# A change to a kernel

A Trainium2 kernel in Tile. Each change is traced through the code before it is run; then its result is given, and at the end why.

## The inputs

From the reference program:

~~~python
kernel_name = 'mk_conv_seq_d2_conv_nchw64_00641c'
def setup_inputs(seed: int = 0):
    np.random.seed(seed)
    _w = jnp.asarray
    def _rec_inputs():
        import jax
        import jax.numpy as jnp
        _gk = jax.random.key(seed)
        x = -0.0005207 + 1.001 * jax.random.normal(jax.random.fold_in(_gk, 1), (8, 64, 64, 64), jnp.float32)
        return x
    x = _rec_inputs()
    def _L0_conv_setup():
        import jax, jax.numpy as jnp
        import numpy as np
        B, C, H, W = (8, 64, 64, 64)
        C8 = C // 8
        key = jax.random.key(seed)
        ks = jax.random.split(key, 4)
        x = jax.random.normal(ks[0], (B, C, H, W), dtype=jnp.float32)
        Wf = jax.random.normal(ks[1], (C8, C), dtype=jnp.float32) * (1.0 / np.sqrt(C))
        Wg = jax.random.normal(ks[2], (C8, C), dtype=jnp.float32) * (1.0 / np.sqrt(C))
        Wh = jax.random.normal(ks[3], (C, C), dtype=jnp.float32) * (1.0 / np.sqrt(C))
        bf = jnp.zeros((C8,), dtype=jnp.float32)
        bg = jnp.zeros((C8,), dtype=jnp.float32)
        bh = jnp.zeros((C,), dtype=jnp.float32)
        return {'x': x, 'Wf': Wf, 'bf': bf, 'Wg': Wg, 'bg': bg, 'Wh': Wh, 'bh': bh}
    _L0_conv_all = _L0_conv_setup()
    _L0_conv_in = {k: v for k, v in _L0_conv_all.items() if k in ('Wf', 'bf', 'Wg', 'bg', 'Wh', 'bh', )}
    del _L0_conv_all
    def _L1_conv_setup():
        import jax, jax.numpy as jnp
        import numpy as np
        GROUPS = 8
        EPS = 1e-05
        def group_norm(x, gamma, beta):
            b, c, h, w = x.shape
            xg = x.reshape(b, GROUPS, c // GROUPS, h, w)
            mu = jnp.mean(xg, axis=(2, 3, 4), keepdims=True)
            var = jnp.mean((xg - mu) ** 2, axis=(2, 3, 4), keepdims=True)
            xn = ((xg - mu) * jax.lax.rsqrt(var + EPS)).reshape(b, c, h, w)
            return xn * gamma[None, :, None, None] + beta[None, :, None, None]
        key = jax.random.key(seed)
        ks = jax.random.split(key, 4)
        b, c, h, w = (4, 64, 64, 64)
        x = jax.random.normal(ks[0], (b, c, h, w), dtype=jnp.float32)
        gamma = jnp.ones((c,), dtype=jnp.float32)
        beta = jnp.zeros((c,), dtype=jnp.float32)
        w_qkv = jax.random.normal(ks[1], (3 * c, c), dtype=jnp.float32) * (1.0 / np.sqrt(c))
        b_qkv = jnp.zeros((3 * c,), dtype=jnp.float32)
        w_proj = jax.random.normal(ks[2], (c, c), dtype=jnp.float32) * (1.0 / np.sqrt(c))
        b_proj = jnp.zeros((c,), dtype=jnp.float32)
        return {'x': x, 'gamma': gamma, 'beta': beta, 'w_qkv': w_qkv, 'b_qkv': b_qkv, 'w_proj': w_proj, 'b_proj': b_proj}
    _L1_conv_all = _L1_conv_setup()
    _L1_conv_in = {k: v for k, v in _L1_conv_all.items() if k in ('gamma', 'beta', 'w_qkv', 'b_qkv', 'w_proj', 'b_proj', )}
    del _L1_conv_all
    return {
        "x": x,
        "L0_conv_Wf": _L0_conv_in["Wf"],
        "L0_conv_bf": _L0_conv_in["bf"],
        "L0_conv_Wg": _L0_conv_in["Wg"],
        "L0_conv_bg": _L0_conv_in["bg"],
        "L0_conv_Wh": _L0_conv_in["Wh"],
        "L0_conv_bh": _L0_conv_in["bh"],
        "L1_conv_gamma": _L1_conv_in["gamma"],
        "L1_conv_beta": _L1_conv_in["beta"],
        "L1_conv_w_qkv": _L1_conv_in["w_qkv"],
        "L1_conv_b_qkv": _L1_conv_in["b_qkv"],
        "L1_conv_w_proj": _L1_conv_in["w_proj"],
        "L1_conv_b_proj": _L1_conv_in["b_proj"],
    }
~~~

## The kernel

This version passes the check below. Parts that the changes do not touch are left out, as marked.

~~~python
from contextlib import ExitStack
import concourse.bass as bass
import concourse.tile as tile
from concourse import mybir
from concourse.bass import ds, ts
from concourse.masks import make_identity
from concourse._compat import with_exitstack
F32 = mybir.dt.float32
F32R = mybir.dt.float32r
I32 = mybir.dt.int32
AF = mybir.ActivationFunctionType
ALU = mybir.AluOpType
AX = mybir.AxisListType
PSUM = bass.MemoryType.PSUM
GROUPS = 8
EPS = 1e-5
CW = 512
P = 128
# ... lines 19 to 23 left out
def kernel_body(
    ctx: ExitStack,
    tc: tile.TileContext,
    x: bass.AP,
    WfT: bass.AP,
    bf: bass.AP,
    WgT: bass.AP,
    bg: bass.AP,
    WhT: bass.AP,
    bh: bass.AP,
    gamma: bass.AP,
    beta: bass.AP,
    WqkvT: bass.AP,
    bqkv: bass.AP,
    WpT: bass.AP,
    bp: bass.AP,
    out: bass.AP,
):
    nc = tc.nc
    args = (x, WfT, bf, WgT, bg, WhT, bh, gamma, beta, WqkvT, bqkv, WpT, bp, out)
    flag = ctx.enter_context(tc.tile_pool(name="flag", bufs=1))
    n_bad = flag.tile([1, 1], I32, name="n_bad")
    fast_path(tc, n_bad, *args)
    reg = nc.values_load(n_bad[0:1, 0:1], min_val=0, max_val=2 * P)
    with tc.If(reg > 0):
        general_path(tc, *args)
@with_exitstack
def fast_path(
    ctx, tc, n_bad, x, WfT, bf, WgT, bg, WhT, bh, gamma, beta, WqkvT, bqkv, WpT, bp, out
):
    nc = tc.nc
    B, C, N = x.shape
    C8 = WfT.shape[1]
    NH = N // 2
    NC = NH // CW
    NT = NH // P
    TPC = CW // P
    GS = C // GROUPS
    const = ctx.enter_context(tc.tile_pool(name="const", bufs=1))
    xpool = ctx.enter_context(tc.tile_pool(name="xpool", bufs=3))
    proj = ctx.enter_context(tc.tile_pool(name="proj", bufs=1))
    ppool = ctx.enter_context(tc.tile_pool(name="ppool", bufs=6))
# ... lines 66 to 73 stand in the diff
        if tensor_last is not None:
            tc.add_manual_dep(
                made.ins,
                tensor_last.name,
                mybir.DependencyInfo(mybir.DependencyClass.NoSync, mybir.DependencyReason.DATA),
                reason="order",
            )
        tensor_last = made.ins
    def matmul(*args, **kwargs):
        in_order(nc.tensor.matmul(*args, **kwargs))
    x_tiles = {}
    def load_x(b):
        t = xpool.tile([P, NH], F32, tag="x", name=f"x_{b}")
        for k in range(2):
            for h in range(2):
                nc.sync.dma_start(
                    t[ts(h, C), ts(k, NH // 2)], x[b, :, ds(h * NH + k * (NH // 2), NH // 2)]
                )
        x_tiles[b] = t
    def both(name, src):
        t = const.tile([P, 1], F32, name=name)
        for h in range(2):
            nc.gpsimd.dma_start(t[ts(h, C), :], column(src))
        return t
    def twice(name, src):
        t = const.tile([P, C], F32, name=name)
        for h in range(2):
            nc.gpsimd.dma_start(t[ts(h, C), :], src)
        return t
    load_x(0)
    w1 = const.tile([P, 2, C8], F32, name="w1")
    fgb = const.tile([P, 1], F32, name="fgb")
    for h in range(2):
        for i, (w, bias) in enumerate(((WfT, bf), (WgT, bg))):
            nc.scalar.dma_start(w1[ts(h, C), i, :], w)
            nc.gpsimd.dma_start(
                fgb[ts(2 * h + i, 4 * C8), :], bias.unsqueeze(0).broadcast_to([4, C8])
            )
    wfg = const.tile([P, 2, 4, C8], F32, name="wfg")
    nc.vector.tensor_copy(wfg, w1.unsqueeze(2).broadcast_to([P, 2, 4, C8]))
    wfg = wfg.rearrange("p i s c -> p (i s c)")
    lane, low = const.tile([P, 1], I32, name="lane"), const.tile([P, 1], I32, name="low")
# ... lines 116 to 127 left out
    ident = const.tile([P, P], F32, name="ident")
    make_identity(nc, ident)
    ones = const.tile([P, C], F32, name="ones")
    nc.vector.memset(ones, 1.0)
    gavg = const.tile([P, 2, GROUPS, GS], F32, name="gavg")
    nc.gpsimd.memset(gavg, 0.5 / GS)
    for h in range(2):
        for half in range(2):
            rows = gavg[ts(half, C), h, :, :]
            nc.gpsimd.affine_select(
                out=rows, in_=rows, compare_op=ALU.is_ge, fill=0.0,
                base=0, pattern=[[-GS, GROUPS], [0, GS]], channel_multiplier=1,
            )
            nc.gpsimd.affine_select(
                out=rows, in_=rows, compare_op=ALU.is_ge, fill=0.0,
                base=GS - 1, pattern=[[GS, GROUPS], [0, GS]], channel_multiplier=-1,
            )
    gavg = gavg.rearrange("p h g s -> p (h g s)")
    QP = 2 * CW // P
    stash = const.tile([P, (2 * B * NC - 1) * QP], F32, name="stash")
    recips = [dram.tile([P, QP], F32, name=f"recips_{i}") for i in range(2 * B * NC)]
    k1 = {}
    def layer1_constants():
        wqk = const.tile([P, 2, C], F32, name="wqk")
        for h in range(2):
            nc.gpsimd.dma_start(
                wqk[ts(h, C), :, :], WqkvT[:, 0 : 2 * C].rearrange("m (i c) -> m i c", i=2)
            )
        wp = twice("wp", WpT)
        wv = const.tile([C, C], F32, name="wv")
        nc.gpsimd.dma_start(wv, WqkvT[:, 2 * C : 3 * C])
        qkb = const.tile([P, 2], F32, name="qkb")
        for h in range(2):
            for i in range(2):
                nc.gpsimd.dma_start(
                    qkb[ts(h, C), i : i + 1], column(bqkv[ds(C if i != h else 0, C)])
                )
        vb = both("vb", bqkv[2 * C : 3 * C])
        pb = both("pb", bp)
        gam = both("gam", gamma)
        bet = both("bet", beta)
        wvt = const.tile([C, 2, C], F32, name="wvt")
# ... lines 170 to 188 stand in the diff
                    matmul(
                        t2[rows, h, i : i + 1], wqk[rows, i ^ h, :], bet[rows, :],
                        start=True, stop=True,
                    )
                matmul(t2[rows, h, 2:3], wvp[rows, :], bet[rows, :], start=True, stop=False)
                matmul(t2[rows, h, 2:3], wp[rows, :], vb[rows, :], start=False, stop=True)
            for h in range(2):
                rows = ts(h, C)
                nc.vector.tensor_add(qkb[rows, :], t2[rows, h, 0:2], qkb[rows, :])
                nc.vector.tensor_add(pb[rows, :], t2[rows, h, 2:3], pb[rows, :])
        return [transposed, product, biases]
    class Attention:
        def __init__(self, b):
            self.b, self.name = b, f"l{self.kind}_{b}"
        def own(self, dtype):
# ... lines 204 to 210 stand in the diff
                        matmul(
                            ps[ts(m, C), h, ts(t, C)], src[ts(h, C), ds(t * P + m * C, C)],
                            w[ts(h, C), :], start=True, stop=True,
                        )
            self.copy_values(
                self.vt[:, :, ts(c, TPC), :],
                ps[:, :, 0 : TPC * C].rearrange("k p (t c) -> k p t c", c=C),
# ... lines 218 to 237 stand in the diff
                        what = esum[:, i, h, :] if self.kind == 0 else esum[:, 0, h, ts(i, width)]
                        matmul(
                            z[row : row + 32, 0:width], ones[:, 0:32], what,
                            start=True, stop=True, tile_position=(0, row),
                        )
                nc.scalar.copy(zs, z[:, 0:width])
                for h in range(2):
                    for i in range(2):
# ... lines 246 to 264 stand in the diff
                result()
                bounds(r, 1)
            def result():
                nc.vector.tensor_mul(raw, raw, r)
                self.residual(raw, c)
            if index == 2 * B * NC - 1:
                return (at_once,)
            return sums, reciprocals, result
    class Layer0(Attention):
        kind = 0
# ... lines 275 to 281 stand in the diff
                    fg = self.own(F32R)
                else:
                    fg = proj.tile([P, 2, NH], F32R, tag="fg", name=f"fg_{self.name}")
                    self.vt = proj.tile([P, 2, NT, C], F32, tag="vt", name=f"vt_{self.name}")
                self.f, self.g = fg[:, 0, :], fg[:, 1, :]
                self.st = small.tile(
# ... lines 288 to 294 stand in the diff
                    lambda c=c: self.values(x_tiles[self.b][:, ts(c, CW)], wh, c),
                    True,
                )
                for c in range(NC)
            ]
# ... lines 300 to 306 stand in the diff
                        ps[ts(j, C), h, :], wfg[ts(h, C), :], xt[ts(h, C), ts(2 * k + j, CW)],
                        start=True, stop=True,
                    )
            full = work.tile([P, 2, CW], F32, tag="full", bufs=1, name=f"full_{n}")
            nc.scalar.activation(full, ps, AF.Identity, bias=fgb)
            high = work.tile([P, 2, CW], F32R, tag="high", bufs=1, name=f"high_{n}")
            nc.vector.tensor_copy(high, full)
            split = high
            nc.vector.scalar_tensor_tensor(
                split, high.bitcast(F32), lowmask, full, op0=ALU.mult, op1=ALU.add
            )
            for j in range(2):
                cols = ts(2 * k + j, CW)
                for h in range(2):
                    for p in range(2):
                        rows = ts(2 * h + p, 32)
                        for i, (dst, half) in enumerate(((self.f, h), (self.g, p))):
                            self.sent = nc.sync.dma_start(
# ... lines 325 to 337 stand in the diff
                    acc[0][ts(h, C), :], self.vt[:, p, t, :], e[:, h, :], start=start, stop=stop
                )
        def total(self, raw, acc):
            nc.scalar.copy(raw, acc[0])
        def residual(self, o, c):
            xc = x_tiles[self.b][:, ts(c, CW)]
            nc.vector.scalar_tensor_tensor(xc, o, hb, xc, op0=ALU.add, op1=ALU.add)
            nc.vector.bn_stats(self.st[:, c, :], xc)
    class Layer1(Attention):
        kind = 1
# ... lines 348 to 354 stand in the diff
        def before(self):
            n = self.name
            xns = {}
            mv = small.tile([P, nc.vector.BN_AGGR_DIM], F32, tag="mv", name=f"mv_{n}")
            mu = small.tile([P, 1], F32, tag="mu", name=f"mu_{n}")
            v = small.tile([P, 1], F32, tag="v", name=f"v_{n}")
            self.mu, self.a = mu, small.tile([P, 1], F32, tag="a", name=f"a_{n}")
# ... lines 362 to 375 stand in the diff
                guess = small.tile([P, 1], I32, tag="guess", name=f"guess_{n}")
                nc.vector.tensor_single_scalar(
                    guess, ve.bitcast(I32), 1, op=ALU.logical_shift_right
                )
                nc.vector.tensor_scalar(
                    guess, guess, -1.0, float(0x5F3759DF), op0=ALU.mult, op1=ALU.add
                )
                y = guess.bitcast(F32)
                w = small.tile([P, 1], F32, tag="w", name=f"w_{n}")
                for i in range(4):
                    nc.vector.scalar_tensor_tensor(w, y, y, ve, op0=ALU.mult, op1=ALU.mult)
                    nc.vector.tensor_scalar(w, w, -0.5, 1.5, op0=ALU.mult, op1=ALU.add)
# ... lines 388 to 394 stand in the diff
                )
            def begin():
                self.parts = self.own(F32)
                self.project(0, xns[0])
            at = [16, 20, 24]
            units = [(at[0], channels, False), (at[1], means, True), (at[2], deviations, True)]
            for c in range(NC):
                s = 30 + 8 * c
                units += [
                    (s - 3, lambda c=c: normal(c), False),
                    (s, begin if c == 0 else lambda c=c: self.project(c, xns[c]), True),
                    (s + 2, lambda c=c: self.values(xns[c], k1["wvp"], c), True),
# ... lines 407 to 413 stand in the diff
                        ps[ts(h ^ i, C), h, :], k1["wqk"][ts(h, C), i, :], xn[ts(h, C), :],
                        start=True, stop=True,
                    )
            cols = ts(c, CW)
            for h in range(2):
                nc.scalar.activation(
                    self.parts[:, h, cols], ps[:, h, :], AF.Identity,
                    bias=k1["qkb"][:, h : h + 1],
                )
                nc.sync.dma_start(
                    self.parts[ts(h, C), 2, cols], self.parts[ts(1 - h, C), h, cols]
                )
        def scores(self, ps, t, p, c):
            for m in range(2):
                for h in range(2):
                    matmul(
                        ps[ts(m, C), h, :],
                        self.parts[ts(h, C), 2 if p == h else 1 - h, ds(t * P + m * C, C)],
                        self.parts[ts(h, C), h, ts(c, CW)], start=True, stop=True,
                    )
        def weigh(self, acc, e, t, p, start, stop):
            for m in range(2):
                for h in range(2):
                    matmul(
                        acc[m][ts(h, C), :], self.vt[ts(m, C), p, t, :], e[ts(m, C), h, :],
                        start=start, stop=stop,
                    )
        def total(self, raw, acc):
            nc.vector.tensor_copy(raw, acc[0])
            return nc.vector.tensor_add(raw, acc[1], raw)
        def residual(self, o, c):
            nc.vector.scalar_tensor_tensor(
                o, o, k1["pb"], x_tiles[self.b][:, ts(c, CW)], op0=ALU.add, op1=ALU.add
            )
            for h in range(2):
                nc.sync.dma_start(out[self.b, :, ds(h * NH + c * CW, CW)], o[ts(h, C), :])
            if c == NC - 1 and self.b + 3 < B:
                load_x(self.b + 3)
    layers0 = [Layer0(b) for b in range(B)]
    layers1 = [Layer1(b, lambda b=b: layers0[b].st) for b in range(B)]
    order = [layers0[0]]
    for b in range(1, B):
        order += [layers0[b], layers1[b - 1]]
    order.append(layers1[B - 1])
# ... lines 458 to 470 stand in the diff
                later.remove(u)
                taken = taken or u[3]
        return due, taken
    for _, u, _ in layers0[0].before():
        u()
    makes = layer1_constants()
    with tc.issue_after(layers0[0].sent.ins):
        for b in (1, 2):
            load_x(b)
    for i, u in enumerate(makes):
        at_step(NT + 2 + 2 * i, u)
    for i, at in enumerate(order):
        if i > 0:
            where = max(k for k in range(i) if order[k].kind == 1 or k == min(i, 2) - 1)
            for s, u, buffer in at.before():
                at_step(where * NC * NT + s, u, buffer)
    ready = []
    acc = esum = first = None
    def weigh(i, j, e, now):
        nonlocal acc, esum, first
        at, c = seq[i]
# ... lines 492 to 500 stand in the diff
            return
        if t == 0:
            first = e
# ... lines 504 to 554 stand in the diff
        )
        least = small.tile([P, 1], F32, tag="least", name=f"least_{i}")
        nc.vector.tensor_reduce(least, ok, axis=AX.X, op=ALU.min)
        nc.vector.tensor_scalar(bad[:, i : i + 1], least, -1.0, 1.0, op0=ALU.mult, op1=ALU.add)
    bounds(stash, 0)
    while later:
        later.pop(0)[2]()
    matmul(bad_ps, bad[:, 0:1], ones[:, 0:1], start=True, stop=False)
    matmul(bad_ps, bad[:, 1:2], ones[:, 0:1], start=False, stop=True)
    nc.vector.tensor_copy(n_bad, bad_ps)
@with_exitstack
def general_path(
    ctx, tc, x, WfT, bf, WgT, bg, WhT, bh, gamma, beta, WqkvT, bqkv, WpT, bp, out
):
    nc = tc.nc
    B, C, N = x.shape
    C8 = WfT.shape[1]
    NT = N // P
    NC = N // CW
    GS = C // GROUPS
    NR = 4
    NH = N // 2
    const = ctx.enter_context(tc.tile_pool(name="g_const", bufs=1))
    xpool = ctx.enter_context(tc.tile_pool(name="g_xpool", bufs=1))
    ppool = ctx.enter_context(tc.tile_pool(name="g_ppool", bufs=3))
    work = ctx.enter_context(tc.tile_pool(name="g_work", bufs=2))
    small = ctx.enter_context(tc.tile_pool(name="g_small", bufs=2))
    ps_s = ctx.enter_context(tc.tile_pool(name="g_ps_s", bufs=3, space=PSUM))
    ps_a = ctx.enter_context(tc.tile_pool(name="g_ps_a", bufs=2, space=PSUM))
    wf = const.tile([C, P], F32, name="wf")
    wg = const.tile([C, P], F32, name="wg")
    fb = const.tile([P, 1], F32, name="fb")
    gb = const.tile([P, 1], F32, name="gb")
    for t in (wf, wg, fb, gb):
        nc.vector.memset(t, 0.0)
    for r in range(NR):
        nc.gpsimd.affine_select(
            out=gb, in_=gb, compare_op=ALU.not_equal, fill=1.0,
            base=-(32 * r + C8), pattern=[[0, 1]], channel_multiplier=1,
        )
    for r in range(NR):
        nc.sync.dma_start(wf[:, ds(32 * r, C8)], WfT)
# ... lines 597 to 638 left out
    t0 = ps_s.tile([P, 2, CW], F32, tag="s", name="pbe_ps")
    nc.tensor.matmul(t0[:C, 0, 0:1], wp, vb, start=True, stop=True)
    nc.vector.tensor_add(pbe, t0[:C, 0, 0:1], pb)
# ... lines 642 to 649 left out
    for i in range(2):
        t = const.tile([P, NT, P], F32, name=f"vt_{i}")
        nc.gpsimd.memset(t[:, :, C:P], 1.0)
        vts.append(t)
    def values_t(vt, src, w, c, name):
        ps = ps_s.tile([P, 2, CW], F32, tag="s", name=name)
# ... lines 656 to 661 left out
    def shift_rows(mx, rows, name):
        negm = small.tile([P, NT], F32, tag="negm", name=f"negm_{name}")
        nc.vector.tensor_reduce(negm, mx, axis=AX.X, op=ALU.max, negate=True)
        ps = ps_s.tile([P, 2, CW], F32, tag="s", name=f"negm_ps_{name}")
        nc.tensor.transpose(ps[:NT, 0, 0:P], negm, ident)
        row = small.tile([NT, P], F32, tag="negr", name=f"negr_{name}")
        nc.vector.tensor_copy(row, ps[:NT, 0, 0:P])
        for r in rows:
            nc.sync.dma_start(r.rearrange("o (t p) -> o t p", p=P), row)
    def normalised(acc, name):
        rden = work.tile([C, CW], F32, tag="rden", name=f"rden_{name}")
        nc.vector.reciprocal(rden, acc[C:P, :])
        o = work.tile([C, CW], F32, tag="o", name=f"o_{name}")
        nc.vector.tensor_mul(o, acc[0:C, :], rden)
        return o
    class Layer0:
        kind = 0
        scale = 1.0
        def __init__(self, xt, vt):
            self.x, self.vt, self.name = xt, vt, "g0"
            self.chunks = [0, 2, 4, 6, 1, 3, 5, 7]
            self.keys = [
                ((2 * h) * (NT // NR) + t, (2 * h + 1) * (NT // NR) + t)
                for t in range(NT // NR)
                for h in range(NR // 2)
            ]
        def before(self):
            self.mx = small.tile([P, NT, NC // 2], F32, tag="mx", name=f"mx_{self.name}")
            yield from (lambda c=c: self.project(c) for c in range(NC))
            yield from (
                lambda i=i, k=k: self.piece(i, k) for i in range(NT) for k in range(NC // 2)
            )
            rows = [f_sb[ds(32 * r + C8, 1), :] for r in range(NR)]
            yield lambda: shift_rows(self.mx, rows, self.name)
        def project(self, c):
            xc = self.x[:, ts(c, CW)]
            ps = ps_s.tile([P, 2, CW], F32, tag="s", name=f"fg_{self.name}_{c}")
# ... lines 699 to 705 left out
            values_t(self.vt, xc, wh, c, f"h_{self.name}_{c}")
        def piece(self, i, k):
            ps = ps_s.tile([P, 2, CW], F32, tag="s", name=f"p1_{self.name}_{i}_{k}")
            for h in range(2):
                c = self.chunks[2 * k + h]
                rows = ds(32 * (c // 2), C8)
                nc.tensor.matmul(
                    ps[:, h, :], f_sb[rows, ts(i, P)], g_sb[rows, ts(c % 2, CW)],
# ... lines 714 to 716 left out
        def scores(self, ps_ap, j, ib):
            r, t = divmod(j, NT // NR)
            rows = ds(32 * r, C8 + 1)
            nc.tensor.matmul(
                ps_ap, g_sb[rows, ts(t, P)], f_sb[rows, ts(ib, CW)], start=True, stop=True
            )
        def finish(self, acc, ib):
            o = normalised(acc, f"{self.name}_{ib}")
            xc = self.x[:, ts(ib, CW)]
            nc.vector.scalar_tensor_tensor(xc, o, hb, xc, op0=ALU.add, op1=ALU.add)
            return None
    class Layer1:
        kind = 1
        scale = C**-0.5
        keys = [(2 * p, 2 * p + 1) for p in range(NT // 2)]
        def __init__(self, xt, vt, out):
            self.x, self.vt, self.out, self.name = xt, vt, out, "g1"
        def before(self):
            self.mx = small.tile([P, NT, NC // 2], F32, tag="mx", name=f"mx_{self.name}")
            yield self.statistics
            yield from (lambda c=c: self.project(c) for c in range(NC))
            yield from (
                lambda i=i, k=k: self.piece(i, k) for i in range(NT) for k in range(NC // 2)
            )
            yield lambda: shift_rows(self.mx, [q_sb[C : C + 1, :]], self.name)
        def statistics(self):
            n = self.name
            xt = self.x
            st = small.tile([C, NC, nc.vector.BN_STATS_DIM], F32, tag="st", name=f"st_{n}")
            for c in range(NC):
                nc.vector.bn_stats(st[:, c, :], xt[:, ts(c, CW)])
            mv = small.tile([C, nc.vector.BN_AGGR_DIM], F32, tag="mv", name=f"mv_{n}")
            nc.vector.bn_aggr(mv, st)
            ps = ps_s.tile([P, 2, CW], F32, tag="s", name=f"gn_{n}")
            nc.tensor.matmul(ps[:C, 0, 0:1], gavg, mv[:, 0:1], start=True, stop=True)
            self.mu = small.tile([C, 1], F32, tag="mu", name=f"mu_{n}")
            nc.vector.tensor_copy(self.mu, ps[:C, 0, 0:1])
            d = small.tile([C, 1], F32, tag="d", name=f"d_{n}")
            nc.vector.tensor_sub(d, mv[:, 0:1], self.mu)
            v = small.tile([C, 1], F32, tag="v", name=f"v_{n}")
            nc.vector.scalar_tensor_tensor(v, d, d, mv[:, 1:2], op0=ALU.mult, op1=ALU.add)
            nc.tensor.matmul(ps[:C, 1, 0:1], gavg, v, start=True, stop=True)
            sd = small.tile([C, 1], F32, tag="sd", name=f"sd_{n}")
            nc.vector.tensor_scalar_add(sd, ps[:C, 1, 0:1], EPS)
            nc.scalar.activation(sd, sd, AF.Sqrt)
            rs = small.tile([C, 1], F32, tag="rs", name=f"rs_{n}")
            nc.vector.reciprocal(rs, sd)
            self.a = small.tile([C, 1], F32, tag="a", name=f"a_{n}")
            nc.vector.tensor_mul(self.a, rs, gam)
        def project(self, c):
            n = f"{self.name}_{c}"
            xn = work.tile([C, CW], F32, tag="xn", name=f"xn_{n}")
            nc.vector.tensor_scalar(
                xn, self.x[:, ts(c, CW)], self.mu, self.a,
                op0=ALU.subtract, op1=ALU.mult,
            )
            nc.vector.tensor_scalar_add(xn, xn, bet)
            ps = ps_s.tile([P, 2, CW], F32, tag="s", name=f"qk_{n}")
            nc.tensor.matmul(ps[:, 0, :], wq, xn, start=True, stop=True)
            nc.tensor.matmul(ps[:, 1, :], wk, xn, start=True, stop=True)
# ... lines 777 to 783 left out
            if c >= NC // 2:
                nc.vector.tensor_scalar_add(
                    k_hi[C:P, ts(c - NC // 2, CW)], ps[C:P, 1, :], kb[C:P, :]
                )
            values_t(self.vt, xn, wv, c, f"v_{n}")
        def piece(self, i, k):
            ps = ps_s.tile([P, 2, CW], F32, tag="s", name=f"p1_{self.name}_{i}_{k}")
# ... lines 791 to 797 left out
        def scores(self, ps_ap, j, ib):
            nc.tensor.matmul(
                ps_ap, k_sb[:, ts(j, P)], q_sb[:, ts(ib, CW)], start=True, stop=True
            )
        def finish(self, acc, ib):
            o = normalised(acc, f"{self.name}_{ib}")
            def projection():
                n = f"{self.name}_{ib}"
                ps = ps_s.tile([P, 2, CW], F32, tag="s", name=f"pr_{n}")
                nc.tensor.matmul(ps[:C, 0, :], wp, o, start=True, stop=True)
                y = work.tile([C, CW], F32, tag="y", name=f"y_{n}")
                nc.vector.scalar_tensor_tensor(
                    y, ps[:C, 0, :], pbe, self.x[:, ts(ib, CW)],
                    op0=ALU.add, op1=ALU.add,
                )
                nc.sync.dma_start(self.out[:, ts(ib, CW)], y)
            return projection
    def pass_two(at):
        late = None
        ready = None
        acc = None
        def weigh(ib, p, e):
            nonlocal acc, late
            if p == 0:
                acc = ps_a.tile([P, CW], F32, tag="a", name=f"acc_{at.name}_{ib}")
            last = len(at.keys) - 1
            for h in range(2):
                nc.tensor.matmul(
                    acc, at.vt[:, at.keys[p][h], :], e[:, h, :],
                    start=(p == 0 and h == 0), stop=(p == last and h == 1),
                )
            if p == last:
                late = at.finish(acc, ib)
        for s in range(NC * len(at.keys)):
            ib, p = divmod(s, len(at.keys))
            ps = ps_s.tile([P, 2, CW], F32, tag="s", name=f"p2_{at.name}_{s}")
            for h in range(2):
                at.scores(ps[:, h, :], at.keys[p][h], ib)
            e = ppool.tile([P, 2, CW], F32, tag="e", name=f"e_{at.name}_{s}")
            nc.scalar.activation(e, ps, AF.Exp, scale=at.scale)
            if ready is not None:
                weigh(*ready)
            ready = (ib, p, e)
            if late is not None and p == 5:
                late()
                late = None
        weigh(*ready)
        if late is not None:
            late()
    with tc.For_i(0, B) as b:
        xt = xpool.tile([C, N], F32, tag="x", name="g_x")
        nc.sync.dma_start(xt, x[ds(b, 1), :, :].rearrange("o c n -> (o c) n"))
        for at in (
            Layer0(xt, vts[0]),
            Layer1(xt, vts[1], out[ds(b, 1), :, :].rearrange("o c n -> (o c) n")),
        ):
            for u in at.before():
                u()
            pass_two(at)
def kernel(**inputs):
# ... lines 858 to 863 left out
    b, c, h, w = a["x"].shape
# ... lines 865 to 881 left out
    for name, v in laid:
        v = _np.ascontiguousarray(v)
        arrays[f"in_{name}_dram"] = v
        args.append(
            nc.dram_tensor(
                f"in_{name}_dram", v.shape, _mybir.dt.from_np(v.dtype), kind="ExternalInput"
            ).ap()
        )
    args.append(
        nc.dram_tensor("out_0_dram", (b, c, h * w), F32, kind="ExternalOutput").ap()
# ... lines 892 to 896 left out
~~~

## The check

Each version is built for the chip and then run in the instruction-level simulator with its race detector on. The run must end, and the outputs must be finite and agree with the reference within bounds. A version can fail by a data race, a semaphore race, a deadlock, NaN or inf, wrong values, a read of memory that it has not written, or a refusal by the build. The simulator fills memory that was never written with NaN and refuses most reads of bytes that still belong to an earlier tile. Tile gives a tile its slot at its first write; tiles of one tag take their slots in the order in which the code first writes them, while other ready work may be reordered; a deadlock over slots is found when the kernel is built. The race detector takes semaphore waits and drains, with what follows from them, as order. Queue order serves between TensorE's matmuls and transposes, except in the row-tile case below; on another engine it does not order a compute instruction's write after an earlier compute instruction's read, whatever the distance. It also counts as data races, when nothing orders them, two engines on one PSUM bank and 32-partition quadrant, reads included; two matmuls from different row tiles of one tiling mode into one bank and quadrant; and two Pool instructions in which different Q7 cores both read or both write the same 16 partitions, the cores being counted from each operand's start partition. A wait on an engine's compute instruction covers its earlier compute instructions. Most reads of SBUF or PSUM bytes last written under another tensor's name are refused, padding included.

## Change 1, to the kernel above

~~~diff
--- before.py
+++ after.py
@@ -66,8 +66,18 @@
     work = ctx.enter_context(tc.tile_pool(name="work", bufs=2))
     small = ctx.enter_context(tc.tile_pool(name="small", bufs=2))
     dram = ctx.enter_context(tc.tile_pool(name="dram", bufs=1, space=bass.MemoryType.DRAM))
-    ps_s = ctx.enter_context(tc.tile_pool(name="ps_s", bufs=3, space=PSUM))
-    ps_a = ctx.enter_context(tc.tile_pool(name="ps_a", bufs=2, space=PSUM))
+    psum = ctx.enter_context(tc.tile_pool(name="psum", bufs=1, space=PSUM))
+    banks = psum.tile([P, 8, CW], F32, name="banks")
+    pairs = [banks[:, 2 * k + 1 : 2 * k + 3, :] for k in range(3)]
+    outer = (0, 7)
+    turn = 0
+    lent = None
+    def pair():
+        nonlocal turn
+        if lent is not None:
+            return pairs[lent]
+        turn += 1
+        return pairs[turn % 3]
     tensor_last = None
     def in_order(made):
         nonlocal tensor_last
@@ -170,19 +180,19 @@
         wvp = const.tile([P, C], F32, name="wvp")
         k1.update(wqk=wqk, qkb=qkb, gam=gam, pb=pb, wvp=wvp)
         def transposed():
-            t0 = ps_s.tile([P, 2, CW], F32, tag="s", name="c_ps0")
+            t0 = pair()
             in_order(nc.tensor.transpose(t0[:C, 0, 0:C], wv, ident[0:C, 0:C]))
             for h in range(2):
                 nc.vector.tensor_copy(wvt[:, h, :], t0[:C, 0, 0:C])
         def product():
-            t1 = ps_s.tile([P, 2, CW], F32, tag="s", name="c_ps1")
+            t1 = pair()
             matmul(
                 t1[:, 0, 0:C], wvt.rearrange("m h c -> m (h c)"), wp[0:C, :],
                 start=True, stop=True,
             )
             nc.vector.tensor_copy(wvp, t1[:, 0, 0:C])
         def biases():
-            t2 = ps_s.tile([P, 2, CW], F32, tag="s", name="c_ps2")
+            t2 = pair()
             for h in range(2):
                 rows = ts(h, C)
                 for i in range(2):
@@ -204,7 +214,7 @@
             self.vt = proj.tile([P, 2, NT, C], F32, tag="v1", bufs=2, name=f"v1_{self.name}")
             return proj.tile([P, 3, NH], dtype, tag="kq", bufs=2, name=f"kq_{self.name}")
         def values(self, src, w, c):
-            ps = ps_s.tile([P, 2, CW], F32, tag="s", name=f"v_{self.name}_{c}")
+            ps = pair()
             for t in range(TPC):
                 for m in range(2):
                     for h in range(2):
@@ -218,20 +228,20 @@
             )
         def finish(self, acc, esum, c, index):
             n = f"{self.name}_{c}"
-            raw = work.tile([P, CW], F32, tag="raw", name=f"raw_{n}")
+            raw = work.tile([P, CW], F32, tag="raw", bufs=4, name=f"raw_{n}")
             copied = self.total(raw, acc)
-            zt = small.tile([P, 2, QP], F32, tag="zt", name=f"zt_{n}")
+            zt = small.tile([P, 2, QP], F32, tag="zt", bufs=5, name=f"zt_{n}")
             width = CW if self.kind == 0 else CW // 2
             if self.kind == 1:
                 with tc.issue_after(copied.ins):
                     nc.vector.tensor_add(esum[:, 0], esum[:, 0], esum[:, 1])
-            r = work.tile([P, CW], F32, tag="r", name=f"r_{n}")
+            r = None
             def sums(spare):
-                if spare:
-                    z = ps_a.tile([P, CW], F32, tag="a", name=f"z_{n}")
+                if spare is not None:
+                    z = banks[:, spare, :]
                 else:
-                    z = ps_s.tile([P, 2, CW], F32, tag="s", name=f"z_{n}")[:, 0, :]
-                zs = work.tile([P, CW], F32, tag="zs", name=f"zs_{n}")[:, 0:width]
+                    z = pair()[:, 0, :]
+                zs = work.tile([P, CW], F32, tag="zs", bufs=1, name=f"zs_{n}")[:, 0:width]
                 for h in range(2):
                     for i in range(2):
                         row = 32 * (2 * h + i)
@@ -246,19 +256,24 @@
                         row = 32 * (2 * h + i)
                         dst = zt[ts(h, C), i, :] if self.kind == 0 else zt[row : row + 32, 0, :]
                         nc.sync.dma_start(dst, zs[row : row + 1, :])
+            def broadcast():
+                nonlocal r
+                r = work.tile([P, CW], F32, tag="r", name=f"r_{n}")
             def reciprocals():
                 zh = zt[:, 0, :]
                 if self.kind == 0:
                     nc.vector.tensor_add(zh, zh, zt[:, 1, :])
                 rt = stash[:, ts(index, QP)]
                 nc.vector.reciprocal(rt, zh)
+                broadcast()
                 dealt = recips[index]
                 nc.sync.dma_start(dealt, rt)
                 for h in range(2):
                     row = dealt[ts(h, C), :].rearrange("p e -> (p e)")
                     nc.sync.dma_start(r[ts(h, C), :], row.partition_broadcast(C))
             def at_once():
-                z = ps_s.tile([P, 2, CW], F32, tag="s", name=f"z_{n}")[:, 0, :]
+                broadcast()
+                z = pair()[:, 0, :]
                 for h in range(2):
                     matmul(z[ts(h, C), :], ones, esum[:, 0, h, :], start=True, stop=True)
                 nc.vector.reciprocal(r, z)
@@ -275,7 +290,6 @@
         copy_values = staticmethod(nc.vector.tensor_copy)
         scale = 1.0
         banks = 1
-        group = 3
         def before(self):
             def begin():
                 if self.b == 1:
@@ -288,7 +302,7 @@
                     [P, NC, nc.vector.BN_STATS_DIM], F32, tag="st", name=f"st_{self.name}"
                 )
                 self.project(0)
-            at = (12, 28) if self.b == 1 else (2, 25)
+            at = (12, 28) if self.b == 1 else (17, 26)
             return [(at[0], begin, True), (at[1], lambda: self.project(1), True)] + [
                 (
                     (34, 36, 42, 44)[c],
@@ -300,7 +314,7 @@
         def project(self, k):
             n = f"{self.name}_{k}"
             xt = x_tiles[self.b]
-            ps = ps_s.tile([P, 2, CW], F32, tag="s", name=f"fg_{n}")
+            ps = pair()
             for j in range(2):
                 for h in range(2):
                     matmul(
@@ -325,13 +339,11 @@
                                 dst[rows, cols].bitcast(F32),
                                 split[ts(2 * j + i, 32), half, :].bitcast(F32),
                             )
-        def scores(self, ps, t, p, c):
-            for h in range(2):
-                rows = ts(2 * h + p, 32)
-                matmul(
-                    ps[:, h, :], self.g[rows, ts(t, P)], self.f[rows, ts(c, CW)],
-                    start=True, stop=True,
-                )
+        def scores(self, ps, t, p, h, c):
+            rows = ts(2 * h + p, 32)
+            matmul(
+                ps, self.g[rows, ts(t, P)], self.f[rows, ts(c, CW)], start=True, stop=True
+            )
         def weigh(self, acc, e, t, p, start, stop):
             for h in range(2):
                 matmul(
@@ -348,7 +360,6 @@
         copy_values = staticmethod(nc.vector.tensor_copy)
         scale = C**-0.5
         banks = 2
-        group = 2
         def __init__(self, b, st):
             super().__init__(b)
             self.st = st
@@ -362,14 +373,14 @@
             def channels():
                 nc.vector.bn_aggr(mv, self.st())
             def means():
-                ps = ps_s.tile([P, 2, CW], F32, tag="s", name=f"gm_{n}")
+                ps = pair()
                 matmul(ps[:, 0, 0:1], gavg, mv[:, 0:1], start=True, stop=True)
                 nc.vector.tensor_copy(mu, ps[:, 0, 0:1])
                 d = small.tile([P, 1], F32, tag="d", name=f"d_{n}")
                 nc.vector.tensor_sub(d, mv[:, 0:1], mu)
                 nc.vector.scalar_tensor_tensor(v, d, d, mv[:, 1:2], op0=ALU.mult, op1=ALU.add)
             def deviations():
-                ps = ps_s.tile([P, 2, CW], F32, tag="s", name=f"gv_{n}")
+                ps = pair()
                 matmul(ps[:, 0, 0:1], gavg, v, start=True, stop=True)
                 ve = small.tile([P, 1], F32, tag="ve", name=f"ve_{n}")
                 nc.vector.tensor_scalar_add(ve, ps[:, 0, 0:1], EPS)
@@ -388,7 +399,7 @@
                     nc.vector.tensor_mul(y, y, w)
                 nc.vector.tensor_mul(self.a, y, k1["gam"])
             def normal(c):
-                xns[c] = work.tile([P, CW], F32, tag="xn", name=f"xn_{n}_{c}")
+                xns[c] = work.tile([P, CW], F32, tag="xn", bufs=1, name=f"xn_{n}_{c}")
                 nc.vector.tensor_scalar(
                     xns[c], x_tiles[self.b][:, ts(c, CW)], mu, self.a,
                     op0=ALU.subtract, op1=ALU.mult,
@@ -407,7 +418,7 @@
                 ]
             return units
         def project(self, c, xn):
-            ps = ps_s.tile([P, 2, CW], F32, tag="s", name=f"qk_{self.name}_{c}")
+            ps = pair()
             for i in range(2):
                 for h in range(2):
                     matmul(
@@ -458,13 +469,14 @@
     seq = [(at, c) for at in order for c in range(NC)]
     later = []
     count = 0
-    def at_step(s, work_, buffer=True):
+    PAIR, BANK = 1, 2
+    def at_step(s, work_, takes=PAIR):
         nonlocal count
-        later.append((s, count, work_, buffer))
+        later.append((s, count, work_, takes))
         later.sort(key=lambda u: u[:2])
         count += 1
     def take(s):
-        due, taken = [], False
+        due, taken = [], 0
         for u in [u for u in later if u[0] <= s]:
             if not (u[3] and taken):
                 due.append(u)
@@ -492,9 +504,7 @@
         t, p = divmod(j, 2)
         n = f"{at.name}_{c}"
         if j == 0:
-            acc = [
-                ps_a.tile([P, CW], F32, tag="a", name=f"acc_{n}_{m}") for m in range(at.banks)
-            ]
+            acc = [banks[:, outer[(c + m) % 2 if at.kind == 0 else m], :] for m in range(at.banks)]
             esum = work.tile([P, 2, 2, CW], F32, tag="esum", name=f"esum_{n}")
         at.weigh(acc, e[:, p], t, p, j == 0, j == 2 * NT - 1)
         if p == 0:
@@ -504,51 +514,116 @@
         else:
             nc.vector.tensor_add(esum, first if t == 1 else esum, e)
         if t == NT - 1:
-            delay, spare = (5, False) if at.kind == 1 else (7, True)
-            if c == NC - 1:
-                spare = i + 1 < len(seq) and seq[i + 1][0].kind == 0
-            elif at.kind == 1 and c == NC - 2 and i + 2 < len(seq) and seq[i + 2][0].kind == 0:
-                delay = NT
-            works = at.finish(acc, esum, c, i)
-            if len(works) == 1:
-                at_step(now, works[0])
-                return
-            sums, reciprocals, result = works
-            at_step(now + delay, lambda: sums(spare), not spare)
-            wait = 4 if i + 1 < len(seq) and seq[i + 1][0].kind == 0 else 3
-            at_step(now + delay + wait, reciprocals, False)
-            at_step(now + delay + 2 * wait, result, False)
-    for i, (at, c) in enumerate(seq):
-        j = 0
-        while j < 2 * NT:
-            due, taken = take(i * NT + (j + at.group) // 2 - 1)
-            blocks = range(j, min(j + (2 if taken else at.group), 2 * NT))
-            group = []
-            for j in blocks:
-                t, p = divmod(j, 2)
-                ps = ps_s.tile([P, 2, CW], F32, tag="s", name=f"s_{at.name}_{c}_{j}")
-                at.scores(ps, t, p, c)
-                group.append((j, ps))
+            finished(i, now)
+    def finished(i, now):
+        nonlocal closed
+        at, c = seq[i]
+        closed = max(closed, 1)
+        next_kind = seq[i + 1][0].kind if i + 1 < len(seq) else 1
+        works = at.finish(acc, esum, c, i)
+        if len(works) == 1:
+            at_step(now, works[0])
+            return
+        sums, reciprocals, result = works
+        delay = 7 if at.kind == 0 else 5
+        if at.kind == 1 and c == NC - 2 and i + 2 < len(seq) and seq[i + 2][0].kind == 0:
+            delay = NT
+        spare = None
+        if next_kind == 0:
+            spare = outer[c % 2 if at.kind == 0 else 1]
+        if at.kind == 1 and c < NC - 1:
+            spare = None
+        at_step(now + delay, lambda: sums(spare), PAIR if spare is None else BANK)
+        layer1 = (i // NC + 1) * NC * NT
+        if at.kind == 0 and at.b > 0 and c < NC - 1:
+            when = layer1 + 1 + 2 * c
+            steps = (when, when + 3)
+        else:
+            wait = 4 if next_kind == 0 else 3
+            steps = (now + delay + wait, now + delay + 2 * wait)
+        at_step(steps[0], reciprocals, 0)
+        at_step(steps[1], result, 0)
+    closed = 1
+    def ended():
+        nonlocal ready, closed
+        closed = max(closed - 1, 0)
+        for u in due:
+            u[2]()
+            if u[3] == BANK:
+                closed = 1
+        for r in ready:
+            weigh(*r, now)
+        ready = new
+    i = 0
+    while i < len(seq):
+        at, c = seq[i]
+        if at.kind == 1:
+            for j in range(0, 2 * NT, 2):
+                now = i * NT + j // 2
+                due, taken = take(now)
+                t = j // 2
+                new = []
+                both_ps = [pair(), pair()]
+                for p in range(2):
+                    at.scores(both_ps[p], t, p, c)
+                e = ppool.tile([P, 2, 2, CW], F32, tag="e", name=f"e_{at.name}_{c}_{t}")
+                for p in range(2):
+                    nc.scalar.activation(e[:, p], both_ps[p], AF.Exp, scale=at.scale)
+                    new.append((i, j + p, e))
+                ended()
+            i += 1
+            continue
+        last = next(k for k in range(i, len(seq) + 1) if k == len(seq) or seq[k][0].kind == 1)
+        units = [
+            (k, t, p, h)
+            for k in range(i, last) for t in range(NT) for p in range(2) for h in range(2)
+        ]
+        u = 0
+        while u < len(units):
+            k, t = units[u][:2]
+            now = k * NT + t
+            due, taken = take(now + 1)
+            if any(j == 0 for _, j, _ in ready):
+                closed = max(closed, 1)
+            free = outer[1]
+            if ready:
+                free = outer[(ready[-1][0] + 1) % 2]
+                if seq[ready[-1][0]][0].kind == 1:
+                    closed = 1
+            room = list(range(1, 7))
+            if closed == 0 and taken != BANK:
+                room = sorted(room + [free])
+            if taken == PAIR:
+                lent = 0 if room[-1] == 7 else 2
+                room = [r for r in room if r not in (2 * lent + 1, 2 * lent + 2)]
+            group = list(zip(units[u : u + len(room)], room))
+            u += len(group)
+            for (k, t, p, h), bank in group:
+                seq[k][0].scores(banks[:, bank, :], t, p, h, seq[k][1])
             new = []
-            for j, ps in group:
-                t, p = divmod(j, 2)
-                if p == 0:
+            while group:
+                (k, t, p, h), bank = group[0]
+                first_ = 2 * p + h
+                n_ = min(4 - first_, len(group))
+                at, c = seq[k]
+                if first_ == 0:
                     e = ppool.tile([P, 2, 2, CW], F32, tag="e", name=f"e_{at.name}_{c}_{t}")
-                nc.scalar.activation(e[:, p], ps, AF.Exp, scale=at.scale)
-                new.append((i, j, e))
-            j = blocks[-1] + 1
-            now = i * NT + j // 2 - 1
-            for u in due:
-                u[2]()
-            for r in ready:
-                weigh(*r, now)
-            ready = new
+                nc.scalar.activation(
+                    e.rearrange("k p h n -> k (p h) n")[:, first_ : first_ + n_, :],
+                    banks[:, bank : bank + n_, :], AF.Exp, scale=at.scale,
+                )
+                new += [(k, 2 * t + p, e) for (k, t, p, h), _ in group[:n_] if h == 1]
+                group = group[n_:]
+            ended()
+            lent = None
+        i = last
+    now = len(seq) * NT
     for r in ready:
-        weigh(*r, len(seq) * NT)
+        weigh(*r, now)
     bad = const.tile([P, 2], F32, name="bad")
-    bad_ps = ps_a.tile([P, CW], F32, tag="a", name="bad_ps")[0:1, 0:1]
+    bad_ps = banks[0:1, 0, 0:1]
     def bounds(recip, i):
-        ok = work.tile(list(recip.shape), F32, tag="zs", name=f"ok_{i}")
+        ok = work.tile(list(recip.shape), F32, tag="zs", bufs=1, name=f"ok_{i}")
         nc.vector.tensor_scalar(ok, recip, 1.0 / SUM_MAX, None, op0=ALU.is_ge)
         nc.vector.scalar_tensor_tensor(
             ok, recip, 1.0 / SUM_MIN, ok, op0=ALU.is_le, op1=ALU.mult
~~~

### Trace

1. The hunks in order:
 - Pools `ps_s`/`ps_a` become one tile `banks` [P, 8, 512] F32 (8 × 2 KiB, all of PSUM), with `pairs` on banks 1-2, 3-4, 5-6 and `outer` = (0, 7).
 - Constants, `values`, `project`, `means` and `deviations` take `pair()`.
 - `finish`: `raw` bufs 4, `zt` 5, `zs` 1; `r` is created in `broadcast()`; `sums` takes a bank number.
 - Layer 0's `at` moves from (2, 25) to (17, 26); `scores` works per h; `xn` bufs 1.
 - `at_step`/`take` carry PAIR or BANK.
 - `weigh` puts accumulators on banks 0 and 7; `finished`, `closed` and `ended` are new; the main loop is new, with layer 0 in groups of up to 7 banks.
 - `bad_ps` is bank 0; `ok` shares the one-slot `zs` tag.

2. Names. `banks` inside methods resolves to `fast_path`'s variable, because class attributes `banks = 1` are not in a method's scope. `lent`, `due`, `new`, `now` are `fast_path` locals seen through closures, and `nonlocal r` makes the new tile visible to `reciprocals`, `at_once` and `result`. No unbound name is found.

3. SBUF growth per partition: `raw` +4096 B, `zs` −2048 B, `xn` −2048 B, `zt` +3 × 64 = 192 B. The net is 192 B. The left-out lines keep the whole sum from being formed exactly; nothing printed shows an overflow.

4. Does a score overwrite live PSUM? Each trip issues scores, then their Exp reads, then `due`, then `weigh`, so scores do not outlive a trip; only accumulators do. Layer 0 chunk k accumulates in `outer[k % 2]`, and scores may borrow `outer[(ready[-1][0] + 1) % 2]`. A crossing to a new chunk must put j == 0 in `ready`, and `closed = max(closed, 1)` then withholds the outer bank. Layer 1 uses both outer banks, and `if seq[ready[-1][0]][0].kind == 1: closed = 1` covers the switch. The bank choice holds.

5. Are the Exp's ranges contiguous? Room is 1..6, 0..6 or 1..7; with a lent pair it is 3..7, 0..4 or 1..4. All are contiguous runs, and `n_` is at most 4 banks, 2048 elements. Row tiles: layer 0 scores from different row groups go to different banks, and a bank's reuse must follow the Exp that read it, which Tile's same-bank tracking orders. This suspicion closes.

6. Slots. For b > 0, `raw` of chunks 0..2 lives until `layer1 + 4 + 2 * c`; with chunk 3 that makes four. The next `raw` is at layer1 + 16, after +4 freed one. `xn` with one slot: during L1_0 the PAIR steps are 17, 20, 21, 24, 26, 30, 32, 34, 36, 37, 38, 40, 42, 44, 46, 48, 54, 56, all distinct, so `values(c)` at 32 + 8c is not pushed past `normal(c+1)` at 35 + 8c.

7. The order of deferred work is a matter of step numbers. L1_0's `before` is scheduled with `where` = 1 (i = 2: only k = 1 qualifies), so `channels` is at 64 + 16 = 80, entered before the main loop with a low `count`. It runs `nc.vector.bn_aggr(mv, self.st())`, which needs `bn_stats` of all four chunks of L0_0. Chunk 3's `bn_stats` is in `residual`, called from `result` at now + 7 + 8 = now + 15, with `now` the start step of the group that finishes chunk 3. Does `now` stay at 64? NC = 4, NT = 16, four units a step, so the groups must be run by hand.

8. Group starts u, with the events that set the size:
 - 0 (closed) → 6 (j == 0, 6) → 12, 19, 26, 33, 40, 47, each 7 units.
 - 47: step 12's PAIR leaves 5 → 52 → 59 → 66.
 - 66 (j == 0, 6; chunk 0 finishes at now = 16, sums due 23) → 72 (PAIR 18, closed, 4) → 76 (PAIR 20, 5) → 81 (7) → 88 (PAIR 22, 5; BANK deferred) → 93 (BANK, 6) → 99 (closed, 6) → 105 (7) → 112 (PAIR 28, 5) → 117 (7) → 124 (7) → 131.
 - 131 (j == 0, 6; chunk 1 finishes at now = 32, sums due 39) → 137 (PAIR 34, closed, 4) → 141 (PAIR 36, 5) → 146 (7) → 153 (BANK, 6) → 159 (6) → 165 (PAIR 42, 5) → 170 (7) → 177 (PAIR 44, 5) → 182 (7) → 189 (7) → 196.
 - 196 (j == 0, 6; chunk 2 finishes at now = 49, sums due 56) → 202 (6) → 208 (7) → 215 (7) → 222 (BANK, 6) → 228 (6) → 234 (7) → 241 (7) → 248 (7) → 255 (7) → 262.

9. Chunk 3's last unit is 255, which the group 255..261 takes. Its weigh is in the next trip, at u = 262, where `now` = 262 // 4 = 65. So `finished(3, 65)` schedules `sums` at 72, `reciprocals` at 76 and `result` at 65 + 7 + 8 = 80.

10. Both `channels` and `result` now have step 80. `later.sort(key=lambda u: u[:2])` breaks the tie by `count`, and `channels` was entered earlier. Both have takes = 0, so neither is deferred, and they leave in the same `take` with `channels` first. `ended` calls `due` in that order, so `bn_aggr` is traced before `bn_stats(self.st[:, 3, :], xc)`.

11. Is there any other writer of `st[:, 3, :]` of l0_0? Printed lines write it only in `residual` with c = 3. L0_0's is the first `st` tile, so its slot holds no earlier `st`. Tile orders accesses by the traced program order: the read waits for chunks 0..2, and chunk 3's write becomes a later write-after-read. The read therefore gets bytes that were never written, on every schedule, and these would be NaN and flow into `mv`, `mu` and `a`.

12. Later images: L0_b's chunk 3 ends in the layer 1 loop at now = layer1 exactly, wait 3, so `result` is at +13, before `channels` at +16. Only the first image has the tie.

13. Weighing: bank choice, slots and operands hold on the printed lines. The group sizes push chunk 3's finish to step 65 and its `result` onto the step of its reader, which sorts first. The forecast is a failure by a read of unwritten statistics; NaN downstream would be the consequence if the read itself were let through.

Verdict before the run: it reads memory that it has not written, or goes out of bounds (chance of passing: 10 in 100).

### Result

The version read memory that it had not written, or went out of bounds.

~~~text
RuntimeError: Attempt to read data for sbuf tensor st_l0_0_200 (id: 22) accessed memory that's partially uninitialized
~~~

## Trying a fix

Steps 8 to 11 of the trace found this fault. The message's `st_l0_0_200` is image 0's statistics tile; its unwritten part is `st[:, 3, :]`. `channels` is entered at 64 + 16 = 80, `result` at 65 + 7 + 8 = 80, and `count` puts the reader first. Moving the reader one step restores the order.

~~~diff
--- before.py
+++ after.py
@@ -408,5 +408,5 @@
                 self.parts = self.own(F32)
                 self.project(0, xns[0])
-            at = [16, 20, 24]
+            at = [17, 20, 24]
             units = [(at[0], channels, False), (at[1], means, True), (at[2], deviations, True)]
             for c in range(NC):
~~~

`channels` of image 0 moves to 81, so even one `take` that holds both puts `result` at 80 first, and `means` stays behind at 84. `channels` takes no bank, so group sizes stay as traced. Later images have `result` at +13 and `channels` at +17, which for all but the last image is level with a layer 0 `begin` that shares no data with it. The slots are unchanged. What remains is a race or a wrong bank that the early stop hid. Chance of passing: 82 in 100.

The patched version passed the check.

The run confirms that one step is enough: with `channels` at 81 the read comes after `result` at 80, and nothing else fails the check; the patched version was not run on a chip. It cures the order. It keeps every hunk of the change and moves `channels` one step later for all images, though only image 0 needed it. Queuing chunk 3's `result` of `layers0[0]` at 79, still after its `reciprocals` at 76, should also serve; that was not run.

## Why change 1 failed

Tile takes dependencies from the order in which the code traces instructions, so a read that is traced before its writer does not wait for it. The sort key `u[:2]` in `at_step` sets that order.

In the passing kernel chunk 3 was weighed in the first group of the next chunk with `now` = 64, so `result` was at 79, one step before its reader.

A chip would be harmed: image 0's normalisation would use whatever bytes lay in chunk 3's slice of `st`. This was not run.

The trace in hindsight. Steps 7 to 11 decided it, and they hold. Step 6 is false in its list, "During L1_0 the PAIR steps are 17, 20, 21": it omits 7. The last chunk of `layers0[1]` finishes at 128 with next kind 1, so `spare` is None and its `sums` is a PAIR at 128 + 7 = 135. The steps stay distinct, so the step's conclusion holds. The patched version, changed only in `at`, shows that bank choice, slots and space meet the check. Step 3 rested on left-out lines for the full SBUF sum. The trace named no second fault, and the run showed none.

To carry over. When a change regroups work that is queued by step number, recompute the step at which each producer is queued and compare it with its consumer's fixed step, ties included.
